# A change to a kernel

A Trainium2 kernel in raw Bass. Each change is traced through the code before it is run; then its result is given, and at the end why.

## The inputs

The reference program's inputs, by name, type and shape:

~~~text
x: float32 [3125, 64]
src: int32 [100000]
dst: int32 [100000]
edge_attr_64: float32 [100000, 64]
edge_type_8: int32 [100000]
edge_weight: float32 [100000]
L0_gnn_W0: float32 [64, 64]
L0_gnn_b0: float32 [64]
L0_gnn_a0: float32 [1, 128]
L0_gnn_ab0: float32 [1]
L0_gnn_W1: float32 [64, 64]
L0_gnn_b1: float32 [64]
L0_gnn_a1: float32 [1, 128]
L0_gnn_ab1: float32 [1]
L0_gnn_W2: float32 [64, 64]
L0_gnn_b2: float32 [64]
L0_gnn_a2: float32 [1, 128]
L0_gnn_ab2: float32 [1]
L1_gnn_u: float32 [16, 64]
L1_gnn_W1a: float32 [128, 128]
L1_gnn_b1a: float32 [128]
L1_gnn_W1b: float32 [128, 64]
L1_gnn_b1b: float32 [64]
L1_gnn_W2a: float32 [192, 128]
L1_gnn_b2a: float32 [128]
L1_gnn_W2b: float32 [128, 64]
L1_gnn_b2b: float32 [64]
L2_gnn_weight: float32 [8, 64, 64]
L2_gnn_self_loop_w: float32 [64, 64]
L3_gnn_W1p: float32 [128, 64]
L3_gnn_b1p: float32 [128]
L3_gnn_W1n: float32 [128, 64]
L3_gnn_b1n: float32 [128]
L3_gnn_W2p: float32 [64, 128]
L3_gnn_b2p: float32 [64]
L3_gnn_W2n: float32 [64, 128]
L3_gnn_b2n: float32 [64]
~~~

## The kernel

This version passes the check below. Parts that the changes do not touch are left out, as marked.

~~~python
import concourse.bass as bass
from concourse import mybir
from contextlib import ExitStack, contextmanager
FP32 = mybir.dt.float32
FP16 = mybir.dt.float16
BF16 = mybir.dt.bfloat16
UINT8 = mybir.dt.uint8
INT32 = mybir.dt.int32
INT16 = mybir.dt.int16
ALU = mybir.AluOpType
ACT = mybir.ActivationFunctionType
AX = mybir.AxisListType
P = 128
N = 3125
E = 100000
D = 64
H = 128
RELS = 8
TN = 125
NT = N // TN
NPAD = NT * P
ET = 784
EPAD = ET * P
NB = 5
NSTEP = NT // NB
BATCH = 4
PRE_JOBS = 8
ET_LOADED = NT * PRE_JOBS * BATCH
CAP = 192
SLOTS = 3
# ... lines 31 to 35 left out
FIELD = H + 3
REC = H + 6
META = REC - H
RING = 3
MARK_SLOTS = 14
FILL = 5
DIRECT = 5
STAGED = PRE_JOBS - DIRECT
PER_LAYER = 36
WIN = 25
NWIN = N // WIN
GROUP_WIN = 5
GROUP = GROUP_WIN * WIN
NGROUP = N // GROUP
COLS = NT * WIN
# ... lines 51 to 69 left out
def weight_sources(d):
    row = lambda a: a.partition_broadcast(P)
    column = lambda a: a.rearrange("(n o) -> n o", o=1)
    at = {}
    for l in range(3):
        at[f"W0{l}"] = d[f"L0_gnn_W{l}"]
        at[f"b_0{l}"] = row(d[f"L0_gnn_b{l}"])
        at[f"a_src{l}"] = row(d[f"L0_gnn_a{l}"][0, :])
        at[f"a_dst{l}"] = row(d[f"L0_gnn_a{l}"][1, :])
        at[f"b_att{l}"] = row(d[f"L0_gnn_ab{l}"])
    at.update({
# ... lines 81 to 88 left out
    return at
# ... lines 90 to 92 left out
    def sem(name):
        held.append(nc.alloc_semaphore(f"{tag}_{name}"))
        return held[-1]
# ... lines 96 to 100 left out
        self.eng, self.sem, self.n = eng, sem, 0
# ... lines 102 to 108 left out
class Program:
    def __init__(self, nc, ctx, dram):
        self.nc, self.ctx, self.dram = nc, ctx, dram
        sb = self.sb
# ... lines 113 to 116 left out
        self.ident16 = sb("ident16", [P, P], FP16)
# ... lines 118 to 125 left out
        self.zero_rec = sb("zero_rec", [P, REC])
# ... lines 127 to 133 left out
        self.table = sb("table", [P, NT, H])
# ... lines 135 to 138 left out
        self.big = sb("big", [P, NT, H])
        self.s_turned = sb("s_turned", [NT, 2, P])
        self.weight = {}
        for name, rows, cols in WEIGHTS:
            self.weight[name] = sb("w_" + name, [rows, cols])
        self.psum = ctx.enter_context(nc.psum_tensor("psum", [P, 8, 512], FP32))
        dram_rows = lambda name, rows, cols: nc.dram_tensor(name, (rows, cols), FP32, kind="Internal").ap()
        self.slots = dram_rows("slots", NSLOT, REC)
        self.recs = nc.dram_tensor("recs", (P, NT * STAGED * BATCH, REC), FP32, kind="Internal").ap()
# ... lines 148 to 152 left out
    def place_slots(self):
        sb = self.sb
        self.slot_lo = sb("slot_lo", [P, NTILE], FP16)
        self.slot_key = sb("slot_key", [P, NTILE], FP16)
# ... lines 157 to 159 left out
    def sb(self, name, shape, dtype=FP32):
        return self.ctx.enter_context(self.nc.sbuf_tensor(name, shape, dtype))
    def psum_cols(self, first_bank, parts, cols):
        flat = self.psum[:, :, :].rearrange("p b c -> p (b c)")
        return flat[0:parts, 512 * first_bank:512 * first_bank + cols]
# ... lines 165 to 168 left out
def setup(k):
    nc, d = k.nc, k.dram
    with ExitStack() as ctx, semaphores(nc, "su") as sem:
        sb = lambda name, shape, dt=FP32: ctx.enter_context(nc.sbuf_tensor(name, shape, dt))
# ... lines 173 to 176 left out
        with nc.Block() as block:
# ... lines 178 to 197 left out
            def _(dve):
                v = nc.vector
                v.memset(k.big[:, :, :], 0.0).then_inc(cleared, 1)
# ... lines 201 to 209 left out
def edge_slots(k, meta):
    nc, d = k.nc, k.dram
    with ExitStack() as ctx, semaphores(nc, "es") as sem:
        sb = lambda name, shape, dt=FP32: ctx.enter_context(nc.sbuf_tensor("es_" + name, shape, dt))
# ... lines 214 to 225 left out
        total, before = sb("total", [P, 1]), sb("before", [P, 2])
        lane_f, tiles_f = sb("lane_f", [P, 1]), sb("tiles_f", [P, 1])
        ps_row, ps_prev = k.psum[0:1, 0, 0:P], k.psum[:, 1, 0:1]
        ps_first, ps_carry = k.psum[:, 2, 0:P], k.psum[:, 3, 0:NT]
        ps_before, ps_all = k.psum[:, 4, 0:1], k.psum[:, 5, 0:1]
        with nc.Block() as block:
# ... lines 232 to 238 left out
            def _(act):
                act.wait_ge(loaded, 4 * 16)
                per = SLOTS * FILL * REC
                flat = k.big[:, :, :].rearrange("p t c -> p (t c)")
# ... lines 243 to 361 left out
class Attention:
    def __init__(self, k):
        nc = k.nc
        self.counts = nc.dram_tensor("edge_counts", (NPAD, NPAD), FP32, kind="Internal").ap()
# ... lines 366 to 371 left out
def edge_keys(k, att, key_s, key_t, base_s, ramp, win_bounds):
    nc, d = k.nc, k.dram
    with ExitStack() as ctx, semaphores(nc, "ek") as sem:
        sb = lambda name, shape, dt=FP32: ctx.enter_context(nc.sbuf_tensor("ek_" + name, shape, dt))
# ... lines 376 to 389 left out
        with nc.Block() as block:
            @block.gpsimd
            def _(pool):
                g = nc.gpsimd
                g.iota(tile_no_i[:, :], pattern=[[1, ET]], base=0, channel_multiplier=0)
                g.iota(first_t_i[:, :], pattern=[[0, 1]], base=0, channel_multiplier=WIN)
# ... lines 396 to 415 left out
            def _(dve):
# ... lines 417 to 422 left out
                chain.link(v.tensor_scalar(first_t[:, 1:2], first_t[:, 0:1], WIN - 1.0, None, ALU.add))
# ... lines 424 to 433 left out
                chain.link(v.scalar_tensor_tensor(key_s[:, 0:ET], hi[:, :], float(WIN), dst[:, :], ALU.mult, ALU.add))
                magic_round(v, chain, window[:, :], dst[:, :], 1.0 / WIN, -0.48)
                chain.link(v.scalar_tensor_tensor(key_s[:, 0:ET], window[:, :], float(COLS - WIN), key_s[:, 0:ET],
# ... lines 437 to 451 left out
                chain.link(v.tensor_scalar(row[:, 2, :], row[:, 1, :], -1.0, None, ALU.add))
                chain.link(v.scalar_tensor_tensor(row[:, 2, :], row[:, 0, :], float(PACK), row[:, 2, :], ALU.mult, ALU.add))
                chain.link(v.tensor_copy(win_bounds[:, :], row[:, 2, :]))
def build_counts(k, att, meta):
    nc = k.nc
    PS_SETS = 3
    with ExitStack() as ctx:
        sb = lambda name, shape, dt=FP32: ctx.enter_context(nc.sbuf_tensor("bc_" + name, shape, dt))
        key_s, key_t = sb("key_s", [P, ET + PAD_TILES]), sb("key_t", [P, ET + PAD_TILES])
        base_s = sb("base_s", [P, NWIN])
        ramp, win_bounds = sb("ramp", [P, COLS], FP16), sb("win_bounds", [1, NWIN], INT32)
        edge_keys(k, att, key_s, key_t, base_s, ramp, win_bounds)
        sem = ctx.enter_context(semaphores(nc, "bc"))
        first_ready, first_used = sem("first_ready"), sem("first_used")
# ... lines 466 to 479 stand in the diff
        side_done, side_taken = sem("side_done"), sem("side_taken")
        scattered = [sem(f"scattered{j}") for j in range(DIRECT)]
        zero_out = sem("zero_out")
        MARK_CHUNKS = [(0, 4)] + [(x, x + 3) for x in range(4, NT, 3)]
        NMARK = len(MARK_CHUNKS)
# ... lines 485 to 491 stand in the diff
        def side_job(g, x):
            if g == 0:
                return x, 6 + x % 2
            at = SIDE_ORDER.index(x)
            return g * SIDES + at + PRE_JOBS - SIDES, 6 + at % 2
        def last_marks(i):
            return NGROUP * SIDES + i + PRE_JOBS - SIDES, 6 + i % 2
        def window_range(eng, at):
            word = eng.value_load(win_bounds[0:1, at:at + 1], min_val=PACK * 0 + 1, max_val=PACK * ET + ET // BUILD)
            bound = "edge_keys bounds it"
            first = nc.s_assert_within(word >> 8, 0, ET, skip_runtime_bounds_check_because=bound)
            return first, nc.s_assert_within(word & (PACK - 1), 1, ET // BUILD, skip_runtime_bounds_check_because=bound)
        def block_count(eng):
# ... lines 505 to 507 left out
        with nc.Block() as block:
            @block.vector
            def _(dve):
                v = nc.vector
                def one_hots(j, first, to_s, to_t, ready):
                    column = lambda a, at: a[:, bass.ds(at, 1)]
                    for u in range(BUILD):
                        t = nc.s_assert_within(first + u, 0, ET + PAD_TILES - 1,
                                               skip_runtime_bounds_check_because="no range ends behind the padding")
                        v.tensor_scalar(to_t[:, u, :], ramp[:, 0:P], column(key_t, t), None, ALU.is_equal)
                        last = v.tensor_scalar(to_s[:, u, :], ramp[:, :], column(key_s, t), column(base_s, j),
                                               ALU.subtract, ALU.is_equal)
                    last.then_inc(ready, 1)
# ... lines 521 to 523 left out
                for at in range(NWIN):
                    first, steps = window_range(dve, at)
                    if at:
                        dve.wait_ge(first_used, at)
                    one_hots(at, first, first_s, first_t, first_ready)
                    before = blocks()
                    with dve.Fori(0, steps) as i:
                        dve.wait_ge(more_used, before + i)
                        dve.sem_inc(fence, 1)
                        one_hots(at, first + (i + 1) * BUILD, more_s, more_t, more_ready)
                    nc.regs_add(done, done, steps)
            @block.tensor
            def _(pe):
                def products(y, from_s, from_t, start, used):
                    for u in range(BUILD):
                        for a, b in ((0, 512), (512, COLS)):
                            last = nc.tensor.matmul(ps[y][:, a:b], from_t[:, u, :], from_s[:, u, a:b],
                                                    start=start and u == 0, stop=True, skip_group_check=True)
                    last.then_inc(used, 1)
                def edge_products(g, j, mark_sum):
                    job, bank = side_job(g, j)
                    pe.wait_ge(attr_in[j], g * 16 + 16)
# ... lines 546 to 552 stand in the diff
                            last.then_inc(summed, 1)
                    last.then_inc(side_done, 1)
                def turn_marks(g, i, job, bank, mark_sum=False):
                    a, b = MARK_CHUNKS[i]
                    pe.wait_ge(above_ready, g + 1)
                    pe.wait_ge(side_taken, job - 1)
                    for t in range(a, b):
                        last = nc.tensor.matmul(k.psum[0:GROUP, bank, (t - a) * P:(t - a + 1) * P], above[:, t, :],
                                                ident[:, :], start=t == a, stop=True, skip_group_check=True)
                        if mark_sum and t == a:
                            last.then_inc(summed, 1)
                    last.then_inc(side_done, 1)
                pe.wait_ge(ident_ready, 1)
                done, blocks = block_count(pe)
# ... lines 567 to 575 stand in the diff
                    with pe.Fori(0, steps) as i:
                        pe.wait_ge(more_ready, before + i)
                        pe.sem_inc(fence, 1)
                        products(y, more_s, more_t, False, more_used)
                    nc.regs_add(done, done, steps)
                    if not sides(g, w):
                        pe.wait_ge(more_used, before + steps)
                        pe.sem_inc(summed, 1)
                    for n, x in enumerate(sides(g, w)):
                        if x < PRE_JOBS:
                            edge_products(g, x, n == 0)
                        else:
                            turn_marks(g - 1, x - PRE_JOBS, *side_job(g, x), n == 0)
                for i in range(NMARK):
                    turn_marks(NGROUP - 1, i, *last_marks(i))
            @block.scalar
# ... lines 592 to 602 stand in the diff
                    if g and j < DIRECT:
                        act.wait_ge(scattered[j], g * (16 * BATCH))
                    if g and j >= DIRECT:
                        act.wait_ge(rec_out[j - DIRECT], g * 16)
                    act.wait_ge(side_done, job + 1)
                    nc.scalar.activation(rec[:, j, :, 0:H], k.psum[:, bank, :].rearrange("p (t c) -> p t c", c=P),
                                         ACT.Copy).then_inc(side_taken, 1)
                    first = (g * PRE_JOBS + j) * BATCH
                    nc.scalar.activation(rec[:, j, :, H:REC], meta[:, first:first + BATCH, :], ACT.Copy)\
                        .then_inc(rec_made, 1)
                def take_marks(g, i, job, bank):
                    a, b = MARK_CHUNKS[i]
                    if i == 0 and g:
                        act.wait_ge(marks_out, g * 16)
                    act.wait_ge(side_done, job + 1)
                    nc.scalar.activation(marks[:, a * P:b * P], k.psum[0:GROUP, bank, 0:(b - a) * P], ACT.Copy)\
# ... lines 619 to 638 stand in the diff
            @block.gpsimd
            def _(pool):
                pool.wait_ge(k.filled, 16 * (NCHUNK // FILL))
                pool.indirect_dma_start(k.slots, bass.IndirectOffsetOnAxis(k.zero_idx[:, 0:1], 0),
                                        k.zero_rec[:, :], None).then_inc(zero_out, 16)
                for g in range(NGROUP):
                    for j in range(DIRECT):
                        first = (g * PRE_JOBS + j) * BATCH
                        if first < ET:
                            pool.wait_ge(rec_made, g * PRE_JOBS + j + 1)
                            for t in range(BATCH):
                                pool.indirect_dma_start(k.slots,
                                                        bass.IndirectOffsetOnAxis(k.idx[:, first + t:first + t + 1], 0),
                                                        rec[:, j, t, :], None).then_inc(scattered[j], 16)
                pool.wait_ge(zero_out, 16)
                for j in range(DIRECT):
                    pool.wait_ge(scattered[j], 16 * BATCH * len(range(j, ET // BATCH, PRE_JOBS)))
            @block.sync
            def _(sp):
# ... lines 658 to 664 stand in the diff
                        first = (g * STAGED + j - DIRECT) * BATCH
                        sp.dma_start(k.recs[:, first:first + BATCH, :], rec[:, j, :, :]).then_inc(rec_out[j - DIRECT], 16)
                def store_marks(g):
                    sp.wait_ge(side_taken, (g + 1) * SIDES + PRE_JOBS if g < NGROUP - 1 else ALL_JOBS)
# ... lines 669 to 675 stand in the diff
                    for j in range(PRE_JOBS):
                        store_rec(g, j)
                        if g + 1 < NGROUP:
# ... lines 679 to 687 stand in the diff
def attention_layer(k, layer, att):
    nc = k.nc
    tag, last_layer = f"a{layer}", layer == 2
    PER_BANK = 7
    spread_first = PER_LAYER - NT
    spread_on = layer < 2
    first_batch = layer * PER_LAYER
    def staged_tile(i):
        i += first_batch
        return (i // STAGED * PRE_JOBS + DIRECT + i % STAGED) * BATCH
    def marks_loaded(g):
        return 16 * (layer * len(range(g % MARK_SLOTS, NGROUP, MARK_SLOTS)) + g // MARK_SLOTS + 1)
    with ExitStack() as ctx, semaphores(nc, tag) as sem:
        sb = lambda name, shape, dt=FP32: ctx.enter_context(nc.sbuf_tensor(f"{tag}_{name}", shape, dt))
        s_all = k.table[:, :, :].rearrange("p t c -> p (t c)")
        shift_2 = k.big[:, :, :].rearrange("p t c -> p (t c)")
        shift_1 = sb("shift_1", [P, NPAD])
        marks, marks_in = att.marks_now, att.marks_in
        s_max, d_group, e_top, e_max = (sb(n, [GROUP, NGROUP]) for n in ("s_max", "d_group", "e_top", "e_max"))
        shifts, shifts_t = sb("shifts", [P, 2 * NGROUP]), sb("shifts_t", [2 * NGROUP, P])
        s_low, s_rest = sb("s_low", [P, NT]), sb("s_rest", [P, NT])
        counts, probs = sb("counts", [P, N]), sb("probs", [P, N])
# ... lines 710 to 719 left out
        moved = sb("moved", [P, RING, BATCH, REC])
# ... lines 721 to 725 left out
        with nc.Block() as block:
            @block.sync
            def _(sp):
                def load_moved(i):
                    if i >= RING:
                        sp.wait_ge(scattered[i % RING], i // RING * (16 * BATCH))
                    first = (i + first_batch) * BATCH
                    sp.dma_start(moved[:, i % RING, :, :], k.recs[:, first:first + BATCH, :]).then_inc(moved_in[i % RING], 16)
                def load_counts(s, c):
                    sp.dma_start(counts[:, chunk[c]], att.counts[s * P:(s + 1) * P, chunk[c]]).then_inc(counts_in[c], 16)
                def load_marks(g):
                    sp.dma_start(marks[:, g % MARK_SLOTS, :], att.marks[g * GROUP:(g + 1) * GROUP, :])\
# ... lines 738 to 742 left out
                with nc.allow_non_contiguous_dma(reason="a few thousand scores"):
                    sp.dma_start(d_group[:, :], att.score_rows[1, :].rearrange("(g p) -> p g", p=P)[0:GROUP, :])\
# ... lines 745 to 747 left out
                for g in range(NGROUP - MARK_SLOTS):
# ... lines 749 to 753 left out
                sp.dma_start(att.shift_rows.rearrange("a (g p) -> (a g) p", p=GROUP), shifts_t[:, 0:GROUP])\
# ... lines 755 to 771 left out
            def _(dve):
# ... lines 773 to 783 left out
                for g in range(NGROUP):
# ... lines 785 to 787 left out
                    products = (shift_1[0:GROUP, :], shift_2[0:GROUP, :])[g % 2]
                    v.tensor_tensor_reduce(out=products, in0=marks[:, g % MARK_SLOTS, :], in1=s_all[0:GROUP, :],
                                           scale=1.0, scalar=0.0, op0=ALU.mult, op1=ALU.max,
                                           accum_out=s_max[:, g:g + 1]).then_inc(marks_used, 1)
                dve.wait_ge(marks_used, NGROUP)
# ... lines 793 to 795 left out
                v.tensor_tensor(shifts[0:GROUP, 0:NGROUP], d_group[:, :], e_max[:, :], ALU.subtract)
                v.scalar_tensor_tensor(shifts[0:GROUP, NGROUP:2 * NGROUP], d_group[:, :], SLOPE, e_max[:, :],
                                       ALU.mult, ALU.subtract).then_inc(shift_step, 1)
                dve.wait_ge(shift_step, 2)
                v.tensor_copy(shifts_t[:, :], k.psum[0:2 * NGROUP, 7, 0:P]).then_inc(shift_step, 1)
                def top(s, c):
                    cols = chunk[c]
                    dve.wait_ge(raised, s * NQ + c + 1)
                    v.scalar_tensor_tensor(tops[:, cols], shift_1[:, cols], s_rest[:, s:s + 1], shift_2[:, cols],
                                           ALU.add, ALU.max).then_inc(topped, 1)
                def mask(s, c):
                    cols = chunk[c]
# ... lines 808 to 810 left out
                    v.scalar_tensor_tensor(probs[:, cols], exps[:, cols], 1.0, counts[:, cols], ALU.min, ALU.mult)\
                        .then_inc(masked, 1)
                def tile(s, first=False):
                    for c in range(NQ):
                        if first:
                            dve.wait_ge(shifts_in[c], 32)
                        top(s, c)
                        if c >= 2 or not first:
# ... lines 819 to 828 left out
                for b in range(0, NT, PER_BANK):
                    dve.wait_ge(turned, b // PER_BANK + 1)
                    n = min(PER_BANK, NT - b)
                    v.tensor_copy(k.acc[0:TN, b:b + n, 0:D + 1],
                                  k.psum[0:TN, b // PER_BANK, 0:n * (D + 1)].rearrange("p (t c) -> p t c", c=D + 1))
            @block.scalar
            def _(act):
                def exponentials(s, c):
                    act.wait_ge(topped, s * NQ + c + 1)
                    act.wait_ge(masked, s * NQ + c + 1)
                    cols = chunk[c]
                    nc.scalar.activation(exps[:, cols], tops[:, cols], ACT.Exp, bias=s_low[:, s:s + 1])\
# ... lines 841 to 846 left out
            def _(pool):
                for i in range(PER_LAYER if spread_on else 0):
                    pool.wait_ge(moved_in[i % RING], i // RING * 16 + 16)
                    for t in range(BATCH):
                        at = staged_tile(i) + t
                        pool.indirect_dma_start(k.slots, bass.IndirectOffsetOnAxis(k.idx[:, at:at + 1], 0),
                                                moved[:, i % RING, t, :], None).then_inc(scattered[i % RING], 16)
                if spread_on:
                    for y in range(RING):
                        pool.wait_ge(scattered[y], 16 * BATCH * len(range(y, PER_LAYER, RING)))
            @block.tensor
            def _(pe):
                pe.wait_ge(shift_step, 1)
                nc.tensor.transpose(k.psum[0:2 * NGROUP, 7, 0:P], shifts[:, :], k.ident[:, :]).then_inc(shift_step, 1)
                def add_up(s, c):
                    pe.wait_ge(masked, s * NQ + c + 1 + NQ)
                    for a in range(CUTS[c], CUTS[c + 1], BANK):
                        b = min(a + BANK, N)
                        last = nc.tensor.matmul(sums[:, a:b], k.z[:, s, 0:D + 1], probs[:, a:b], start=s == 0, stop=True,
                                                skip_group_check=True)
                    last.then_inc(used, 1)
# ... lines 868 to 873 left out
                for t in range(NT):
                    at = (t % PER_BANK) * (D + 1)
                    to, tile = k.psum[0:TN, t // PER_BANK, at:at + D + 1], sums_t[:, t * TN:(t + 1) * TN]
                    if last_layer:
                        last = nc.tensor.transpose(to, tile, k.ident[0:D + 1, 0:D + 1])
                    else:
                        last = nc.tensor.matmul(to, tile, w_next[:, :], start=True, stop=True)
                    if t % PER_BANK == PER_BANK - 1 or t == NT - 1:
                        last.then_inc(turned, 1)
# ... lines 883 to 889 left out
def edge_pass(k, tag, kind, pieces, table, width, cols):
    nc = k.nc
    LOADS, READ_AHEAD = 5, 3
    SPELL_AHEAD, LOOK_AHEAD = 6, 3
    ROW_SLOTS, DST_SLOTS, MSG_SLOTS, SUM_SLOTS = 8, 4, 4, 3
    edges, relations = kind == "edges", kind == "relations"
    HOT_SLOTS = 2 if relations else 8
# ... lines 897 to 904 left out
    with ExitStack() as ctx, semaphores(nc, tag) as sem:
        sb = lambda name, shape, dt=FP32: ctx.enter_context(nc.sbuf_tensor(f"{tag}_{name}", shape, dt))
        described, spelled, hot_made, looked_up = sem("described"), sem("spelled"), sem("hot_made"), sem("looked_up")
        key_taken, rows_taken, msg_made, dst_made = sem("key_taken"), sem("rows_taken"), sem("msg_made"), sem("dst_made")
        added, evacuated, step = sem("added"), sem("evacuated"), sem("step")
# ... lines 910 to 917 left out
        if edges:
            rec = sb("rec", [P, LOADS, FILL * SLOTS, REC])
            sums = sb("sums", [P, SUM_SLOTS, SLOTS, FIELD])
            square = sb("square", [P, 2, SLOTS * P])
        if relations:
            rows = sb("rows", [P, ROW_SLOTS, SLOTS, width])
            key_rows = sb("key_rows", [P, 2, SLOTS * P], FP16)
# ... lines 925 to 927 left out
        else:
            hot_src = sb("hot_src", [P, HOT_SLOTS, SLOTS * P], BF16)
            msg = sb("msg", [P, MSG_SLOTS, SLOTS, cols])
        if kind == "near":
            factor = sb("factor", [P, MSG_SLOTS, SLOTS, 2])
        left_rec, left_f = sb("left_rec", [P, REC]), sb("left_f", [P, 1])
        left_no = sb("left_no", [P, 1], INT32)
        left_row, left_out = sb("left_row", [P, width]), sb("left_out", [P, FIELD])
        left_dst = k.big
        wide = 3 * D if relations else cols
        def key_bank(n):
            return k.psum[:, n % KEY_BANKS, 0:SLOTS * P]
        def row_bank(n):
            if relations:
                return k.psum[:, 2 + 2 * (n % 2):4 + 2 * (n % 2), :]
            return k.psum[:, KEY_BANKS + n % ROW_BANKS, 0:SLOTS * found].rearrange("p (s c) -> p s c", c=found)
        def targets(c):
            first = k.slot_dst[:, c * SLOTS:(c + 1) * SLOTS]
            return bass.AP(first.tensor, first.offset, [[NTILE, P], [1, 2], [1, 2], [0, P]])
        def sum_bank(j):
            return k.psum[:, 6 + j % 2, 0:2 * wide].rearrange("p (w c) -> p w c", c=wide)
        with nc.Block() as block:
            @block.sync
            def _(sp):
# ... lines 952 to 957 left out
                if edges:
                    for b in range(NCHUNK // FILL):
                        if b >= LOADS:
                            sp.wait_ge(rows_taken, (b - LOADS + 1) * FILL)
                        first = b * FILL * SLOTS * P
                        source = k.slots[first:first + FILL * SLOTS * P, :]
                        sp.dma_start(rec[:, b % LOADS, :, :].rearrange("p (c s) f -> p c (s f)", s=SLOTS),
# ... lines 965 to 982 left out
            def _(pool):
                for n, c in enumerate(FETCHES):
                    if n >= ROW_SLOTS:
                        pool.wait_ge(added, FETCHES[n - ROW_SLOTS] + 1)
                    for s in range(SLOTS):
                        at = c * SLOTS + s
                        pool.indirect_dma_start(rows[:, n % ROW_SLOTS, s, 0:width], None, table,
                                                bass.IndirectOffsetOnAxis(k.slot_rel[:, at:at + 1], 0))\
                            .then_inc(rows_in[n % ROW_SLOTS], 16)
                left_count = pool.value_load(k.left_tiles[0:1, 0:1], min_val=1, max_val=EPAD // P)
                with pool.Fori(0, left_count) as i:
                    pool.wait_ge(left_idx, i + 1)
                    pool.sem_inc(fence, 1)
                    pool.indirect_dma_start(left_row[:, :], None, table,
                                            bass.IndirectOffsetOnAxis(left_no[:, 0:1], 0)).then_inc(left_rows, 16)
            @block.vector
            def _(dve):
                v, chain = nc.vector, Chain(dve, step)
                def describe(b):
                    got = rec[:, b % LOADS, :, :]
                    at = slice(b * FILL * SLOTS, (b + 1) * FILL * SLOTS)
                    i, pair = b * FILL % NT, b * FILL // NT
                    dve.wait_ge(rec_in[b % LOADS], 16 * (b // LOADS + 1))
                    first = k.tile_first[:, i:i + FILL, :].rearrange("p t s -> p (t s)")
                    v.tensor_scalar(k.slot_dst[:, at], got[:, :, H + 4], -float(2 * P * pair), None, ALU.add)
                    v.tensor_copy(k.slot_w[:, at, :], got[:, :, H + 1:H + 3])
                    v.scalar_tensor_tensor(k.slot_rel[:, at], got[:, :, H + 3], float(RELS), got[:, :, H + 5],
                                           ALU.mult, ALU.add)
                    chain.link(v.tensor_tensor(k.slot_lo[:, at], got[:, :, H + 3], first, ALU.subtract))
                    v.scalar_tensor_tensor(k.slot_key[:, at], got[:, :, H + 5], float(P), k.slot_lo[:, at],
                                           ALU.mult, ALU.add).then_inc(described, 1)
                def hot_source(c):
# ... lines 1015 to 1018 left out
                    for rel in range(RELS):
                        last = v.tensor_scalar(hot_src[:, n % HOT_SLOTS, rel, :], key_rows[:, n % 2, :],
                                               k.lane[:, rel:rel + 1], None, ALU.is_equal)
                    last.then_inc(hot_made, 1)
# ... lines 1023 to 1038 left out
                def message(c):
                    got = looked(c)
                    if edges:
# ... lines 1042 to 1044 left out
                        v.tensor_tensor(sums[:, c % SUM_SLOTS, :, :], got, rec[:, c // FILL % LOADS, part:part + SLOTS, 0:FIELD],
# ... lines 1046 to 1078 left out
                dve.wait_ge(evacuated, NPAIR)
                left_count = dve.value_load(k.left_tiles[0:1, 0:1], min_val=1, max_val=EPAD // P)
                with dve.Fori(0, left_count) as i:
# ... lines 1082 to 1118 left out
                    for b in range(0, NT, 4):
                        n = min(4, NT - b)
                        bank = k.psum[:, b // 4, :].rearrange("p (t c) -> p t c", c=P)
                        last = v.tensor_tensor(to[:, b:b + n, 0:main], to[:, b:b + n, 0:main], bank[:, 0:n, 0:main], ALU.add)
                    if edges:
                        last = v.tensor_tensor(k.acc[:, :, H:FIELD], k.acc[:, :, H:FIELD],
                                               k.psum[:, 7, 0:NT * 3].rearrange("p (t c) -> p t c", c=3), ALU.add)
                    last.then_inc(left_free, 1)
                dve.wait_ge(left_free, 2)
                if relations:
                    chain.link(v.tensor_tensor(k.table[:, :, 0:D], k.table[:, :, 0:D], k.table[:, :, D:2 * D], ALU.add))
                    v.tensor_tensor(k.acc[:, :, 0:D], k.acc[:, :, 0:D], k.table[:, :, 0:D], ALU.add)
            @block.scalar
            def _(act):
                def take_key(c):
# ... lines 1134 to 1137 left out
                    nc.scalar.activation(key_rows[:, n % 2, :], key_bank(n), ACT.Copy).then_inc(key_taken, 1)
                def take_rows(c):
# ... lines 1140 to 1144 left out
                    nc.scalar.activation(msg[:, n % MSG_SLOTS, 0:2, :], got[:, 0, 0:6 * D].rearrange("p (s c) -> p s c", s=2),
                                         ACT.Copy)
                    nc.scalar.activation(msg[:, n % MSG_SLOTS, 2, :], got[:, 1, 0:3 * D], ACT.Copy).then_inc(msg_made, 1)
# ... lines 1148 to 1168 left out
                def evacuate(j):
                    act.wait_ge(added, (j + 1) * NT)
                    n = min(2, NT - 2 * j)
                    if relations:
                        nc.scalar.activation(k.table[:, 2 * j:2 * j + n, :], sum_bank(j)[:, 0:n, D:3 * D], ACT.Copy)
                    main = D if relations else wide
                    nc.scalar.activation(k.acc[:, 2 * j:2 * j + n, 0:main], sum_bank(j)[:, 0:n, 0:main], ACT.Copy)\
                        .then_inc(evacuated, 1)
                nc.scalar.preload_act_table(ACT.Copy)
# ... lines 1178 to 1193 left out
            def _(pe):
                def spell(c):
# ... lines 1196 to 1201 left out
                    for s in range(SLOTS):
                        at = c * SLOTS + s
                        last = nc.tensor.matmul(key_bank(n)[:, s * P:(s + 1) * P], key[:, at:at + 1].broadcast_to([P, P]),
                                                k.ident16[:, :], start=s == 0, stop=True, skip_group_check=True)
                    last.then_inc(spelled, 1)
                def look_up(c):
# ... lines 1208 to 1213 left out
                    if relations:
                        if n >= 2:
                            pe.wait_ge(msg_made, n - 1)
                        for s in range(SLOTS):
                            to = got[:, s // 2, s % 2 * 3 * D:(s % 2 + 1) * 3 * D]
                            for r in range(RELS):
                                last = nc.tensor.matmul(to, hot_src[:, n % HOT_SLOTS, r, s * P:(s + 1) * P], pieces[:, row, r, :],
                                                        start=s != 1 and r == 0, stop=True, skip_group_check=True)
                    else:
                        if n >= ROW_BANKS:
                            pe.wait_ge(rows_taken, LOOKUPS[n - ROW_BANKS] + 1)
                        for s in range(SLOTS):
                            for piece in range(3):
                                last = nc.tensor.matmul(got[:, s, :], hot_src[:, n % HOT_SLOTS, s * P:(s + 1) * P],
                                                        pieces[:, row, piece, :], start=s == 0 and piece == 0, stop=True,
                                                        skip_group_check=True)
                    last.then_inc(looked_up, 1)
                def add_up(c):
# ... lines 1232 to 1240 left out
                    if i == 0 and j >= 2:
                        pe.wait_ge(evacuated, j - 1)
                    for w in range(min(2, NT - 2 * j)):
                        for s in range(2):
                            if not relations:
                                hot, got, width_now = hot_dst, msg[:, c % MSG_SLOTS, w + s, :], cols
# ... lines 1247 to 1250 left out
                            last = nc.tensor.matmul(sum_bank(j)[:, w, 0:width_now], hot[:, c % DST_SLOTS, w, s, :], got,
                                                    start=i == 0 and w == 0 and s == 0, stop=True,
                                                    skip_group_check=True)
                    last.then_inc(added, 1)
# ... lines 1255 to 1261 left out
                pe.wait_ge(evacuated, NPAIR)
                left_count = pe.value_load(k.left_tiles[0:1, 0:1], min_val=1, max_val=EPAD // P)
                with pe.Fori(0, left_count) as i:
# ... lines 1265 to 1269 left out
                    for t in range(NT):
                        last = nc.tensor.matmul(k.psum[:, t // 4, t % 4 * P:t % 4 * P + main], left_dst[:, t, :],
                                                left_out[:, 0:main], start=t % 4 == 0, stop=True, skip_group_check=True)
                    if edges:
                        for t in range(NT):
                            last = nc.tensor.matmul(k.psum[:, 7, t * 3:t * 3 + 3], left_dst[:, t, :], left_out[:, H:FIELD],
                                                    start=t == 0, stop=True, skip_group_check=True)
                    last.then_inc(left_sum, 1)
class NodePhase:
    def __init__(self, k, tag):
        self.k, self.tag = k, tag
        self.before = self.load = self.store = self.after = None
        self.w_mid = self.w_out = self.mid_bias = None
        self.kdim = self.cols = 0
# ... lines 1284 to 1288 left out
    def build(self):
        k, nc, tag = self.k, self.k.nc, self.tag
        with semaphores(nc, tag) as sem:
# ... lines 1292 to 1301 left out
            width = P if self.cols <= P else 512
            ps_out = k.psum_cols(3 if width > P else 4, P, NB * width).rearrange("p (t c) -> p t c", c=width)
            with nc.Block() as block:
                @block.vector
                def _(dve):
# ... lines 1307 to 1309 left out
                    if self.load:
                        def store_step(i):
# ... lines 1312 to 1314 left out
                            self.store(i, ps_out[:, :, 0:self.cols]).then_inc(stored, 1)
# ... lines 1316 to 1329 left out
                def _(pe):
                    if self.global_bias:
                        nc.tensor.matmul(k.psum[:, 7, 0:1], k.weight["W2a_u"][:, :], k.weight["c_u"][:, :],
                                         start=True, stop=True).then_inc(self.fold_out, 1)
                    if self.load:
                        with pe.Fori(0, NSTEP) as i:
                            pe.wait_ge(staged, i + 1)
                            pe.sem_inc(fence, 1)
                            for j in range(NB):
                                last = nc.tensor.transpose(ps_t[:, j * P:(j + 1) * P],
                                                           k.node_in[:, j, 0:self.kdim], k.ident[:, :])
                            last.then_inc(turned, 1)
# ... lines 1342 to 1344 left out
                            if self.w_mid is not None:
                                for a, b in ((0, 512), (512, NB * P)):
                                    last = nc.tensor.matmul(ps_mid[:, a:b], self.w_mid, k.node_inT[0:self.kdim, a:b],
                                                            start=True, stop=True)
                                last.then_inc(mid_sum, 1)
# ... lines 1350 to 1354 left out
                            for j in range(NB):
                                last = nc.tensor.matmul(ps_out[:, j, 0:self.cols], turned_in[0:rows, j * P:(j + 1) * P],
                                                        self.w_out, start=True, stop=True)
                            last.then_inc(out_sum, 1)
                    if self.least:
                        pe.wait_ge(self.fold_in, 1)
                        nc.tensor.transpose(k.psum[0:1, 7, 0:P], k.per_node[:, 0, 0:1], k.ident[:, :])\
                            .then_inc(self.fold_out, 1)
                        pe.wait_ge(self.fold_in, 2)
                        nc.tensor.matmul(k.psum[:, 7, 256:257], k.ones[0:1, :], k.per_node[0:1, 0, 1:2],
# ... lines 1365 to 1370 left out
                def _(act):
# ... lines 1372 to 1376 left out
                    if self.load:
                        with act.Fori(0, NSTEP) as i:
                            act.wait_ge(turned, i + 1)
                            nc.scalar.activation(k.node_inT[0:self.kdim, :], ps_t[:, :], ACT.Copy).then_inc(copied, 1)
# ... lines 1381 to 1424 left out
def attention_nodes(k, layer, att):
# ... lines 1426 to 1429 left out
        phase.kdim, phase.cols, phase.w_out = D, D, w[f"W0{layer}"][:, :]
# ... lines 1431 to 1437 left out
        phase.before = before
    def after(dve, chain):
# ... lines 1440 to 1448 left out
        v.tensor_reduce(k.per_node[0:1, 0, 1:2], k.psum[0:1, 7, 0:P], AX.X, ALU.min).then_inc(phase.fold_in, 1)
# ... lines 1450 to 1457 left out
    phase.after = after
# ... lines 1459 to 1470 left out
    phase.kdim, phase.cols, phase.w_out = D, H, k.weight["W1a_node"][:, :]
# ... lines 1472 to 1479 left out
    phase.before, phase.after = before, after
# ... lines 1481 to 1487 left out
    phase.kdim, phase.cols, phase.w_out = H, D, k.weight["W1b"][:, :]
# ... lines 1489 to 1506 left out
    phase.before, phase.store = before, store
# ... lines 1508 to 1512 left out
    phase.kdim, phase.cols = 2 * D, D
# ... lines 1514 to 1522 left out
    phase.before, phase.after = before, after
# ... lines 1524 to 1527 left out
def relation_table(k, pieces):
    phase, v = NodePhase(k, "rt"), k.nc.vector
    wide = k.big[:, 0:RELS * D * NB // H, :].rearrange("p t c -> p (t c)").rearrange("p (t c) -> p t c", c=RELS * D)
    phase.kdim, phase.cols, phase.w_out = D, RELS * D, k.weight["Wrel"][:, :]
    phase.load = lambda i: v.tensor_copy(k.node_in[:, :, 0:D], k.x[:, bass.ds(i * NB, NB), :])
    def store(i, ps):
        by_relation = lambda a: a.rearrange("p t (r f) -> p t r f", r=RELS)
        value, rest = by_relation(wide[:, 0:NB:2, :]), by_relation(k.rel_rest[:, :, :])
        to = pieces[:, bass.ds(i * LOOKED_UP, LOOKED_UP), :, :]
        part = lambda j: to[:, :, :, j * D:(j + 1) * D]
        v.tensor_copy(wide[:, :, :], ps).then_inc(phase.inner, 1)
# ... lines 1539 to 1551 left out
    phase.kdim, phase.cols, phase.w_out = D, D, k.weight["Wself"][:, :]
# ... lines 1553 to 1565 left out
    phase.after = after
# ... lines 1567 to 1576 left out
    phase.kdim, phase.cols = 2 * D, 2 * D
# ... lines 1578 to 1588 left out
    phase.before, phase.after = before, after
# ... lines 1590 to 1604 left out
    phase.after = after
# ... lines 1606 to 1622 left out
INTS = ("src", "dst", "dst_rows", "src_rank", "dst_rank", "type_rank")
def program(nc, dram, out):
    with ExitStack() as ctx:
# ... lines 1626 to 1633 left out
        with nc.sbuf_tensor("marks_now", [GROUP, MARK_SLOTS, NPAD], UINT8) as att.marks_now, semaphores(nc, "am") as sem:
# ... lines 1635 to 1640 left out
        with nc.sbuf_tensor("edge_pieces", [P, NT, 3, FIELD], BF16) as pieces:
# ... lines 1642 to 1645 left out
        with nc.sbuf_tensor("rel_pieces", [P, looked_up, RELS, 3 * D], BF16) as pieces:
# ... lines 1647 to 1649 left out
        with nc.sbuf_tensor("near_pieces", [P, NT, 3, D + 2], BF16) as pieces:
# ... lines 1651 to 1653 left out
        with nc.sbuf_tensor("far_pieces", [P, NT, 3, H], BF16) as pieces:
# ... lines 1655 to 1657 left out
def layout(inputs):
# ... lines 1659 to 1677 left out
    attr = np.zeros((EPAD, D), a["edge_attr_64"].dtype)
# ... lines 1679 to 1692 left out
def kernel(**inputs):
# ... lines 1694 to 1697 left out
    dram = {name: nc.dram_tensor("in_" + name, tuple(shape), INT32 if name in INTS else FP32, kind="ExternalInput").ap()
# ... lines 1699 to 1701 left out
    return run(nc, [arrays], core_ids=[0]).results[0]["out"].reshape(NT, P, D)[:, :TN].reshape(N, D)
~~~

## The check

Each version is built for the chip and then run in the instruction-level simulator with its race detector on. The run must end, and the outputs must be finite and agree with the reference within bounds. A version can fail by a data race, a semaphore race, a deadlock, NaN or inf, wrong values, a read of memory that it has not written, or a refusal by the build. The simulator fills memory that was never written with NaN and refuses most reads of bytes that still belong to an earlier tile.

## Change 1, to the kernel above

~~~diff
--- before.py
+++ after.py
@@ -466,14 +466,16 @@
         more_ready, more_used = sem("more_ready"), sem("more_used")
         summed, evacuated, above_ready, fence = sem("summed"), sem("evacuated"), sem("above_ready"), sem("fence")
         ident_ready = sem("ident_ready")
-        counts_out, marks_out = sem("counts_out"), sem("marks_out")
+        counts_out, marks_out = [sem("counts_out0"), sem("counts_out1")], sem("marks_out")
         first_s, first_t = sb("first_s", [P, BUILD, COLS], FP16), sb("first_t", [P, BUILD, P], FP16)
         more_s, more_t = sb("more_s", [P, BUILD, COLS], FP16), sb("more_t", [P, BUILD, P], FP16)
-        counts, above = sb("counts", [P, NT, GROUP]), sb("above", [P, NT, GROUP], FP16)
+        counts, above = sb("counts", [P, 2, NT, 2 * GROUP]), sb("above", [P, NT, GROUP], FP16)
         ident = sb("ident", [P, P], FP16)
         marks = sb("marks", [GROUP, NPAD], UINT8)
         ps = [k.psum_cols(2 * y, P, COLS) for y in range(PS_SETS)]
-        rec, attr = sb("rec", [P, PRE_JOBS, BATCH, REC]), sb("attr", [D, PRE_JOBS, BATCH * P])
+        rec = sb("rec", [P, PRE_JOBS, BATCH, REC])
+        attr_rows = lambda j, a: a[0:D, :, :].rearrange("p t c -> p (t c)")[:, j * BATCH * P:(j + 1) * BATCH * P]
+        attr = [attr_rows(j, k.table) if j < 6 else attr_rows(j - 6, k.h) for j in range(PRE_JOBS)]
         rec_made = sem("rec_made")
         attr_in = [sem(f"attr_in{j}") for j in range(PRE_JOBS)]
         rec_out = [sem(f"rec_out{j}") for j in range(STAGED)]
@@ -485,7 +487,9 @@
         SIDE_AFTER = ((0, 1, 2), (3, 4, 5), (8, 9, 6), (10, 11, 12, 7), (13, 14, 15))
         SIDE_ORDER = [x for after in SIDE_AFTER for x in after]
         SIDES = len(SIDE_ORDER)
-        BACK = (2, 2, 5, 3, 3)
+        def count_cols(g):
+            first = g % 2 * GROUP
+            return counts[:, g // 2 % 2, :, first:first + GROUP]
         ALL_JOBS = NGROUP * SIDES + PRE_JOBS - SIDES + NMARK
         def sides(g, w):
             return [x for x in SIDE_AFTER[w] if x < PRE_JOBS or g > 0]
@@ -546,7 +550,7 @@
                     if job >= 2:
                         pe.wait_ge(side_taken, job - 1)
                     for t in range(BATCH):
-                        last = nc.tensor.matmul(k.psum[:, bank, t * P:(t + 1) * P], attr[:, j, t * P:(t + 1) * P],
+                        last = nc.tensor.matmul(k.psum[:, bank, t * P:(t + 1) * P], attr[j][:, t * P:(t + 1) * P],
                                                 k.weight["W1a_edge"][:, :], start=t == 0, stop=True,
                                                 skip_group_check=True)
                         if mark_sum and t == 0:
@@ -567,9 +571,9 @@
                 for at in range(NWIN):
                     g, w = at // GROUP_WIN, at % GROUP_WIN
                     _, steps = window_range(pe, at)
-                    y = w % PS_SETS
-                    if at + 1 > BACK[w]:
-                        pe.wait_ge(evacuated, at + 1 - BACK[w])
+                    y = at % PS_SETS
+                    if at >= PS_SETS:
+                        pe.wait_ge(evacuated, at + 1 - PS_SETS)
                     pe.wait_ge(first_ready, at + 1)
                     products(y, first_s, first_t, True, first_used)
                     before = blocks()
@@ -592,11 +596,12 @@
             def _(act):
                 def take_window(g, w):
                     act.wait_ge(summed, g * GROUP_WIN + w + 1)
-                    if w == 0 and g:
-                        act.wait_ge(counts_out, g * 16)
-                        act.wait_ge(above_ready, g)
-                    nc.scalar.activation(counts[:, :, w * WIN:(w + 1) * WIN],
-                                         ps[w % PS_SETS].rearrange("p (t c) -> p t c", c=WIN), ACT.Copy)\
+                    if w == 0 and g % 2 == 0 and g >= 4:
+                        act.wait_ge(counts_out[g // 2 % 2], g // 4 * 16)
+                        act.wait_ge(above_ready, g - 2)
+                    nc.scalar.activation(count_cols(g)[:, :, w * WIN:(w + 1) * WIN],
+                                         ps[(g * GROUP_WIN + w) % PS_SETS].rearrange("p (t c) -> p t c", c=WIN),
+                                         ACT.Copy)\
                         .then_inc(evacuated, 1)
                 def take_rec(g, j):
                     job, bank = side_job(g, j)
@@ -619,20 +624,16 @@
                         .then_inc(side_taken, 1)
                 def find_above(g):
                     act.wait_ge(evacuated, (g + 1) * GROUP_WIN)
-                    nc.scalar.activation(above[:, :, :], counts[:, :, :], ACT.Sign).then_inc(above_ready, 1)
+                    nc.scalar.activation(above[:, :, :], count_cols(g), ACT.Sign).then_inc(above_ready, 1)
                 nc.scalar.preload_act_table(ACT.Copy)
                 for g in range(NGROUP):
                     for w in range(GROUP_WIN):
-                        if w >= 2 or g == 0:
-                            take_window(g, w)
+                        take_window(g, w)
                         for x in sides(g, w):
                             if x < PRE_JOBS:
                                 take_rec(g, x)
                             else:
                                 take_marks(g - 1, x - PRE_JOBS, *side_job(g, x))
-                        if w == 1 and g:
-                            take_window(g, 0)
-                            take_window(g, 1)
                     find_above(g)
                 for i in range(NMARK):
                     take_marks(NGROUP - 1, i, *last_marks(i))
@@ -658,7 +659,7 @@
                 by_source = att.counts.rearrange("(t p) c -> p t c", p=P)
                 def load_attr(g, j):
                     first = (g * PRE_JOBS + j) * (BATCH * P)
-                    sp.dma_start(attr[:, j, :], k.dram["edge_attr_64"][:, first:first + BATCH * P]).then_inc(attr_in[j], 16)
+                    sp.dma_start(attr[j], k.dram["edge_attr_64"][:, first:first + BATCH * P]).then_inc(attr_in[j], 16)
                 def store_rec(g, j):
                     sp.wait_ge(rec_made, g * PRE_JOBS + j + 1)
                     if j >= DIRECT:
@@ -669,7 +670,9 @@
                     sp.dma_start(att.marks[g * GROUP:(g + 1) * GROUP, :], marks[:, :]).then_inc(marks_out, 16)
                 def store_counts(g):
                     sp.wait_ge(evacuated, (g + 1) * GROUP_WIN)
-                    sp.dma_start(by_source[:, :, g * GROUP:(g + 1) * GROUP], counts[:, :, :]).then_inc(counts_out, 16)
+                    y, first = g // 2 % 2, g // 2 * 2 * GROUP
+                    cols = (g + 1) * GROUP - first
+                    sp.dma_start(by_source[:, :, first:first + cols], counts[:, y, :, 0:cols]).then_inc(counts_out[y], 16)
                 for j in range(PRE_JOBS):
                     load_attr(0, j)
                 for g in range(NGROUP):
@@ -679,9 +682,12 @@
                             load_attr(g + 1, j)
                     if g:
                         store_marks(g - 1)
-                    store_counts(g)
+                    if g % 2 or g == NGROUP - 1:
+                        store_counts(g)
                 store_marks(NGROUP - 1)
-                sp.wait_ge(counts_out, 16 * NGROUP)
+                pairs = (NGROUP + 1) // 2
+                for y in range(2):
+                    sp.wait_ge(counts_out[y], 16 * len(range(y, pairs, 2)))
                 sp.wait_ge(marks_out, 16 * NGROUP)
                 for j in range(STAGED):
                     sp.wait_ge(rec_out[j], 16 * NGROUP)
~~~

### Trace

1. Hunks in order.
   - `counts_out` becomes a list of two semaphores.
   - `counts` grows from [P, 25, 125] to [P, 2, 25, 250] FP32.
   - `attr` leaves its own SBUF tensor for views of `k.table` (j 0 to 5) and `k.h` (j 6, 7).
   - `BACK` goes and `count_cols(g)` arrives.
   - `edge_products` indexes `attr[j]`.
   - PE uses PSUM set `at % 3` and waits for `evacuated` at `at + 1 - 3`.
   - `take_window` gets a new buffer, set and reuse wait. `find_above` reads `count_cols(g)`.
   - The Activation order becomes window 0 to 4, with no deferral of windows 0 and 1.
   - `load_attr` writes `attr[j]`.
   - `store_counts` covers two groups, runs on odd g and g=24, and the final waits are split.

2. PSUM sets. COLS is 625, so `psum_cols(2*y, P, COLS)` occupies banks 2y and 2y+1, that is 0 to 5. Side jobs use banks 6 and 7. Window at=3 writes set 0 and waits for `evacuated` >= 1, which is window 0, the last user of set 0. At=5 (g=1, w=0) writes set 2 and waits for 3, which covers window 2. At=124 writes set 1 and waits for 122, which covers window 121, also set 1. The count identifies windows only if they are evacuated in order. The new loop calls `take_window(g, w)` in plain order and reads `ps[(g * GROUP_WIN + w) % PS_SETS]`, the same set. Does a start flag reach another set? The Trainium skill's PSUM page limits the clearing to the bank written, and no two sets share a bank. No collision remains between these users.

3. Could Activation and PE block each other? SIDES is 16 and NMARK is 8. In group g >= 1 the first job is J = 16g - 8. PE increments `summed` for a window on the first matmul of its first side job, which waits for `side_taken` >= J - 1, so jobs through J - 2. Activation takes all earlier windows' jobs before the window, so that wait is met. Only J + 2 needs job J taken, and by then `summed` has let Activation through the window. For g=0, w=4 there are no sides, and PE does `pe.wait_ge(more_used, before + steps)` and then `pe.sem_inc(summed, 1)`.

4. Marks in the new order. In group g, `turn_marks(g - 1, 0)` is the first job of w=2 and carries its `summed` increment. It waits for `above_ready` >= g. `find_above(g-1)` stands at the end of Activation's group g-1, before window (g,0). Its own wait is `evacuated` >= 5g, all in preceding instructions. `find_above(g)` overwrites `above` only after Activation has waited for `side_done` of the last marks of g-1, since `sides(g, 4)` is (13, 14, 15). No cycle and no overwrite appears here.

5. Reuse of `counts`. The pair number is g//2 and the buffer is its parity.
   - g=0 to 3 fill both buffers for the first time, with no wait needed.
   - g=4, w=0 rewrites buffer 0 and waits for `counts_out[0]` >= 16: pair 0 stored.
   - g=6 waits for `counts_out[1]` >= 16: pair 1.
   - g=8 waits for `counts_out[0]` >= 32: pairs 0 and 2.
   - g=24 is pair 12 and waits for 96: pairs 0, 2, 4, 6, 8, 10, six stores.
   The Sign reader of the old second half is `find_above(g-3)`, which brings `above_ready` to g-2, as waited. Odd g has no wait. Its half belongs to the same buffer, whose wait was passed at the preceding even g on the same engine, and the store read both halves. That closes the odd half too.

6. Can an unfinished DMA fill another's count? Pair p+2 is issued after `evacuated` reaches windows that Activation writes only after waiting for pair p in full. So each list entry has one store in flight, which the Trainium skill's DMA page asks for. The last waits are pairs = 13, y=0: 7*16, y=1: 6*16. The stores number 7 and 6.

7. SP order. Iteration g stores recs and loads attributes, then runs `store_marks(g-1)`, then `store_counts`. Activation's wait at g=4 needs the store at the end of iteration 1. That store waits for `evacuated` >= 10, and `store_marks(0)` ahead of it for `side_taken` >= 24, exactly the jobs through group 1 (2*16 - 8). Neither lies ahead of Activation's group 4. `take_marks(g-1, 0)` at group g needs `marks_out` through group g-2, issued at the end of iteration g-1. No deadlock there.

8. Shapes of the store. For g=1: first=0, cols=250. For g=3: first=250. For g=24: first=3000, cols=3125-3000=125, buffer 0. The source `counts[:, y, :, 0:cols]` is [128, 25, cols] and the destination slice has the same shape. For g=24 only 0:125 is sent, the half that group 24 wrote. Every byte sent was written: five windows of 25 columns per group. The runs are 1000 B, 25 per partition, far below the descriptor limit. `find_above` reads [P, 25, 125] with row step 250 and writes the same shape; all later dims stay in the partition.

9. The `attr` views. `k.table` is [P, 25, 128], so 3200 columns, and six slices of 512 end at 3072. Slices for `k.h` end at 1024. Its declaration is left out; a [P, NT, D] tensor would offer 1600. The matmul operand `attr[j][:, t * P:(t + 1) * P]` is 64 partitions from 0, FP32, as the old tensor's was. Its writer is `load_attr`, and its reader waits `attr_in[j]`. Is group g+1's load ahead of group g's reader? `store_rec(g, j)` comes first on SP and waits for `rec_made` g*8+j+1; that copy follows Activation's `side_done` wait for this job, after PE read the slice. The j numbering in `rec_made` must match Activation's order: `SIDE_ORDER` visits edge jobs 0 to 7 ascending. It does.

10. Is anything live in `k.table` or `k.h` then? No printed line of `build_counts` reads either. `k.filled` concerns zero filling, whose printed source is `k.big`. `attention_layer` later uses `k.table` as `s_all`, with its loads in left-out lines. Whether `k.h` carries a value across `build_counts`, and when it is first written, stands in left-out lines. This is not decided by print.

11. Space. `counts` adds 50000 - 12500 = 37500 B, and `attr` gave back 8*512*4 = 16384 B, so net +21116 B per partition. BUILD, the persistent tensors and meta's lifetime are partly left out, so no total can be formed. One semaphore more is negligible for `counts_out`.

12. Weighing. The PSUM rotation, pair buffers, counters and engine order all close. The riskiest new access is the attribute load into `k.table` and `k.h`. Within the block it closes on `sp.wait_ge(rec_made, g * PRE_JOBS + j + 1)`. Its liveness outside, and the 21 KB, are the remaining doubts, ranked as space first (H), then wrong values through `k.h`. No printed line shows either happening. The forecast is that the version passes.

Verdict before the run: it passes the check (chance of passing: 80 in 100).

### Result

The version passed the check. It also gave the right result on a Trainium2 chip.

## Why change 1 passed

A near version failed with a data race:

~~~text
RaceCondition: Single-core race (core 0)
WRITE(big) without proper synchronization with prior op READ(big) that updates fl_filled to 1040, but this WRITE only waited on fl_filled >= 0. Both are SDMA packets (numbered per (queue, engine) ring, over the whole run, in the order their producers registered them): prior is packets on HWDGE queue of Activation (qActDynamicHW) engines 0,1,2,3,4,5,6,7,8,9,10,11,12,13,14,15 (#64 on engine 0); current is packets on HWDGE queue of SP (qSPDynamicHW) engines 0,1,2,3,4,5,6,7,8,9,10,11,12,13,14,15 (#49 on engine 0): different DMA queues, and nothing but a waited semaphore orders packets across queue [cut]
[cut]
~~~

From that version to this one:

~~~diff
--- before.py
+++ after.py
@@ -476,5 +476,5 @@
         rec = sb("rec", [P, PRE_JOBS, BATCH, REC])
         attr_rows = lambda j, a: a[0:D, :, :].rearrange("p t c -> p (t c)")[:, j * BATCH * P:(j + 1) * BATCH * P]
-        attr = [attr_rows(j, k.big) if j < 6 else attr_rows(j - 6, k.h) for j in range(PRE_JOBS)]
+        attr = [attr_rows(j, k.table) if j < 6 else attr_rows(j - 6, k.h) for j in range(PRE_JOBS)]
         rec_made = sem("rec_made")
         attr_in = [sem(f"attr_in{j}") for j in range(PRE_JOBS)]
~~~

The easiest place to break was where the attribute loads now land. `load_attr(0, j)` stands at the head of the SP block with no wait printed before it, so the memory it overwrites must have no earlier DMA still reading it. `k.big` fails that: in `edge_slots` Activation takes `flat = k.big[:, :, :]`, the likely zero source of the slot filling that `k.filled` counts, although the DMA line itself is left out. The only printed wait on that count in `build_counts` is Pool's `pool.wait_ge(k.filled, 16 * (NCHUNK // FILL))`, which does not hold SP.

The near version put the first six slices in `k.big`. Its message names that pair: an Activation queue READ(big) taking `fl_filled` to 1040, against an SP WRITE that waited on 0. The rule, that only a waited semaphore orders packets across queues, is in the message, and the Trainium skill's DMA page agrees. In this version `attr_rows(j, k.table) if j < 6` removes the overlap. In the kernel before, `attr` was its own tensor. Later loads are held by `sp.wait_ge(rec_made, g * PRE_JOBS + j + 1)`.

The `counts` reuse holds through its per-buffer `counts_out` waits and the `above_ready` wait beside them. This version gave the right result on a chip; no chip run of the near one is shown.

The trace in hindsight. The forecast was right. Steps 9 and 10 came nearest to the deciding place: step 10 noted that the zero filling's "printed source is `k.big`" and that no printed line of `build_counts` reads `k.table` or `k.h`. Step 12 is incomplete: its closing `rec_made` wait covers loads of group g+1, while `load_attr(0, j)` passes no printed wait, and only the choice of tensor protects it. Step 10 left `k.h` open on left-out lines, and step 11 left the growth of 21116 B (37500 - 16384) without a total; the pass settles both for this kernel. The recounted `evacuated`, `counts_out` (7 and 6 stores) and `side_taken` (24) values hold.

To carry over. When a private load buffer is replaced by a view of a shared tensor, look for DMAs from an earlier phase that may still be reading that tensor, and check that the queue issuing the first load, not just another engine, is ordered behind their completion.
